# A change to a kernel

A Trainium2 kernel in raw Bass. Each change is traced through the code before it is run; then its result is given, and at the end why.

## The inputs

From the reference program:

~~~python
kernel_name = 'mk_adj_resnorm_d2_adj_r2_edbdba'
_drawn_inputs = setup_inputs
def setup_inputs(seed: int=0):
    np.random.seed(seed)
    _w = jnp.asarray
    def _rec_inputs():
        import jax
        import jax.numpy as jnp
        _gk = jax.random.key(seed)
        x = -0.0005207 + 1.001 * jax.random.normal(jax.random.fold_in(_gk, 1), (8192, 128), jnp.float32)
        _a = jax.random.bernoulli(jax.random.fold_in(_gk, 2), 0.000488281, (8192, 8192))
        _a = jnp.logical_or(_a, jnp.swapaxes(_a, -1, -2))
        _a = jnp.logical_or(_a, jnp.eye(8192, dtype=bool))
        adj = _a.astype(jnp.int32)
        return (x, adj)
    x, adj = _rec_inputs()
    def _L0_gnn_setup():
        import jax, jax.numpy as jnp
        import numpy as np
        ALPHA = 0.2
        MASK_VAL = -9000000000000000.0
        key = jax.random.key(seed)
        k1, k2, k3, k4 = jax.random.split(key, 4)
        N, Fin, Fout = (4096, 128, 128)
        h = jax.random.normal(k1, (N, Fin), dtype=jnp.float32)
        adj = jax.random.randint(k2, (N, N), 0, 2, dtype=jnp.int32)
        W = jax.random.normal(k3, (Fin, Fout), dtype=jnp.float32) * 0.06
        a = jax.random.normal(k4, (2 * Fout, 1), dtype=jnp.float32) * 0.06
        return {'h': h, 'adj': adj, 'W': W, 'a': a}
    _L0_gnn_all = _L0_gnn_setup()
    _L0_gnn_in = {k: v for k, v in _L0_gnn_all.items() if k in ('W', 'a')}
    del _L0_gnn_all
    def _L1_gnn_setup():
        import jax, jax.numpy as jnp
        import numpy as np
        N = 8192
        F_IN = 128
        F_OUT = 128
        key = jax.random.key(seed)
        k1, k2, k3 = jax.random.split(key, 3)
        x = jax.random.normal(k1, (N, F_IN), dtype=jnp.float32)
        adj = jax.random.randint(k2, (N, N), 0, 2, dtype=jnp.int32)
        stdv = np.sqrt(6.0 / (2 * F_IN + F_OUT)).astype(np.float32)
        weight = jax.random.uniform(k3, (2 * F_IN, F_OUT), dtype=jnp.float32, minval=-stdv, maxval=stdv)
        bias = jnp.zeros((F_OUT,), dtype=jnp.float32)
        return {'x': x, 'adj': adj, 'weight': weight, 'bias': bias}
    _L1_gnn_all = _L1_gnn_setup()
    _L1_gnn_in = {k: v for k, v in _L1_gnn_all.items() if k in ('weight', 'bias')}
    del _L1_gnn_all
    return {'x': x, 'adj': adj, 'L0_gnn_W': _L0_gnn_in['W'], 'L0_gnn_a': _L0_gnn_in['a'], 'L1_gnn_weight': _L1_gnn_in['weight'], 'L1_gnn_bias': _L1_gnn_in['bias']}
def setup_inputs(seed=0):
    import zlib
    import numpy as np
    out = dict(_drawn_inputs(seed))
    spreads = {'L1_gnn_bias': (0.0, 0.1)}
    factors = {}
    for name, (base, spread) in spreads.items():
        noise = np.random.default_rng([zlib.crc32(name.encode()), seed]).standard_normal(out[name].shape)
        drawn = base * np.exp(spread * noise) if base else spread * noise
        out[name] = jnp.asarray(drawn.astype(out[name].dtype))
    for name, factor in factors.items():
        out[name] = (out[name] * factor).astype(out[name].dtype)
    return out
~~~

## The kernel

This version passes the check below. Parts that the changes do not touch are left out, as marked.

~~~python
from contextlib import ExitStack
import concourse.bass as bass
from concourse import mybir
ALU = mybir.AluOpType
ACT = mybir.ActivationFunctionType
AX = mybir.AxisListType
F32 = mybir.dt.float32
BF16 = mybir.dt.bfloat16
F16 = mybir.dt.float16
F8 = mybir.dt.float8e4
U16 = mybir.dt.uint16
I32 = mybir.dt.int32
P = 128
BITS = 16
WPT = P // BITS
TPG = 2
GROUP = TPG * P
WPG = TPG * WPT
UNIT = 16
HALF = 8
MASK_SLOTS = 4
BIG = 2.0 ** 80
X_SCALE = 2.0 ** 11
E_SCALE = 2.0 ** 14
F8_ONE = 2.0 ** -9
ADJ_SLOTS = 2
RING_1 = 4
EPS = 1e-5
ALPHA = 0.2
def adj_resnorm_kernel(nc, x, adj, w0, a0, w1, b1, consts, out):
    N, F = x.shape
    NG = N // GROUP
    NJ = N // P
    UPG = NJ // UNIT
    FD = F + 1
    ROW = 2 * FD
    XB = 4
    NX = NJ // XB
    COLS = UNIT * P
    WPU = UNIT * WPG
    s_dram = nc.dram_tensor("s_rows", [NJ, P], F32, kind="Internal").ap()
    x1_dram = nc.dram_tensor("x1_rows", [N, F], F32, kind="Internal").ap()
    parts_dram = nc.dram_tensor("x1_parts", [N, ROW], F16, kind="Internal").ap()
    ctx = ExitStack()
    with ctx:
        def sb(name, shape, dt):
            return ctx.enter_context(nc.sbuf_tensor(name, shape, dt))
        def sem(name):
            return ctx.enter_context(nc.semaphore(name))
        words = sb("words", [P, NG, NJ * WPG], U16)
        factors = sb("factors", [P, 2, NJ, ROW], F16)
# ... lines 52 to 58 left out
        one = sb("one", [P, 24], F32)
# ... lines 60 to 65 left out
        rows_y = sb("rows_y", [P, TPG, F], F32)
        parts = sb("parts", [P, TPG, ROW], F16)
        stats = sb("stats", [P, TPG, 6], F32)
        mv = sb("mv", [P, TPG, 2], F32)
        wh_top = sb("wh_top", [P, NX], F32)
        ident = consts_sb[:, 0:P]
        s_col, t_col, t_big, e_col, f_col, u_col, v_col, y_col, uy_col, vy_col, e_den, f_den = \
            (cols[:, k, :] for k in range(12))
        t_max, t_top, wh_max, wh_one, neg_t, neg_ft, inv_wh, scale_e, ones, sum_x = (one[:, k:k + 1] for k in range(10))
        minus_half, inv_den, flag, var_eps, rstd = (one[:, k:k + 2] for k in range(10, 20, 2))
        nd = row_sums[:, :, 0:FD]
        hidden = row_sums[:, :, 0:F]
        exp_in = part_sums[:, :, 0:F]
        wh = words[:, NG // 2:, :].rearrange("p g w -> p (g w)").bitcast(F32)[:, 0:NJ * F]\
            .rearrange("p (j f) -> p j f", f=F)
        early = words[:, 2:NG // 2, :].rearrange("p g w -> p (g w)").bitcast(F32)
        sizes, at, early_of = dict(product=2 * UNIT * F, x_in=2 * XB * F, x_t=2 * XB * F, wq=F + 2, w_turn=P, a_sb=2,
                                   s_turn=P, sum_xb=P), 0, {}
        for name, size in sizes.items():
            early_of[name] = early[:, at:at + size]
            at += size
        product = early_of["product"].rearrange("p (k j f) -> p k j f", k=2, f=F)
        x_in = early_of["x_in"].rearrange("p (k j f) -> p k j f", k=2, f=F)
        x_t = early_of["x_t"].rearrange("p (k n) -> p k n", k=2)
        wq, w_turn, a_sb, s_turn, sum_xb = (early_of[n] for n in ("wq", "w_turn", "a_sb", "s_turn", "sum_xb"))
        ring_1 = adj_ring[:, :, :, :].rearrange("p s t c -> p (s t c)").bitcast(BF16)\
            .rearrange("p (s j r) -> p s j r", s=RING_1, j=UNIT)
        turned = pos_ring[:, 0, :, :].rearrange("p j r -> p (j r)").bitcast(F32)[:, 0:2 * TPG * P]
        acc = [ctx.enter_context(nc.psum_tensor(f"acc{k}", [P, 512], F32)) for k in range(2 * TPG)]
        pack_ps = [ctx.enter_context(nc.psum_tensor(f"pack_ps{k}", [P, 512], F32)) for k in range(2)]
        turn_ps = [ctx.enter_context(nc.psum_tensor(f"turn_ps{k}", [P, 512], F32)) for k in range(2)]
        consts_in, w0_in, a0_in, w1_in, bias_in = (sem(n) for n in "consts_in w0_in a0_in w1_in bias_in".split())
        x_in_sem = [sem("x_in0"), sem("x_in1")]
        adj_in = [sem("adj_in0"), sem("adj_in1")]
        s_row_in = [sem("s_row_in0"), sem("s_row_in1")]
        rows_in, rows1_in = sem("rows_in"), sem("rows1_in")
        parts_in = [sem(f"parts_in{k}") for k in range(NJ // HALF)]
        s_out, x1_out, parts_out, y_out = (sem(n) for n in "s_out x1_out parts_out y_out".split())
        pack_w_ok, ones_ok, half_ok, tail_ok = (sem(n) for n in "pack_w_ok ones_ok half_ok tail_ok".split())
        w_turned, w_turn_ok, wa_made, wa_ok = (sem(n) for n in "w_turned w_turn_ok wa_made wa_ok".split())
        x_turned, x_t_ok, wh_made, wh_ok, top_ok = (sem(n) for n in "x_turned x_t_ok wh_made wh_ok top_ok".split())
        s_turned, s_turn_ok, sum_x_ok, sum_xb_ok = (sem(n) for n in "s_turned s_turn_ok sum_x_ok sum_xb_ok".split())
# ... lines 108 to 111 left out
        ef_ok, product_ok, high_ok, factors_ok = (sem(n) for n in "ef_ok product_ok high_ok factors_ok".split())
        packed, words_ok, unpacked = (sem(n) for n in "packed words_ok unpacked".split())
        score_ok, pos_ok, mask_ok, mask_used, acc_done = (sem(n) for n in "score_ok pos_ok mask_ok mask_used acc_done".split())
        pos_copied, neg_added, nd_ok, flag_ok, full_ok, inv_den_ok, hidden_ok, exp_in_ok, exp_ok, elu_ok = (
            sem(n) for n in "pos_copied neg_added nd_ok flag_ok full_ok inv_den_ok hidden_ok exp_in_ok exp_ok elu_ok".split())
        y_ok, stats_ok, mv_ok, var_ok, rstd_ok, x1_ok, high_part, low_part = (
            sem(n) for n in "y_ok stats_ok mv_ok var_ok rstd_ok x1_ok high_part low_part".split())
        mask1_ok, mask1_used, acc1_done, copied1, nd1_ok, inv1_ok, mean1_ok, turned1, turned1_ok, proj1_ok, xb1_ok = (
            sem(n) for n in ("mask1_ok mask1_used acc1_done copied1 nd1_ok inv1_ok mean1_ok turned1 turned1_ok "
                             "proj1_ok xb1_ok").split())
        y1_ok, stats1_ok, mv1_ok, var1_ok, rstd1_ok, out_ok = (
            sem(n) for n in "y1_ok stats1_ok mv1_ok var1_ok rstd1_ok out_ok".split())
        x_tiles = x.rearrange("(j p) f -> p j f", p=P)
# ... lines 125 to 133 left out
        def _(sp):
            def load_adj(g, c):
                sp.wait_ge(packed, UPG * g + c + 1)
                for t in range(TPG):
                    sp.dma_start(adj_ring[:, c % ADJ_SLOTS, t, :],
                                 adj_tiles[g, t, :, :, c * COLS:(c + 1) * COLS])\
                        .then_inc(adj_in[c % ADJ_SLOTS], 16)
            def load_s(g, slot):
                sp.dma_start(s_row[:, slot, :], s_rows[g, :].partition_broadcast(P)).then_inc(s_row_in[slot], 16)
            def store_x1(g):
                sp.wait_ge(x1_ok, TPG * (g + 1))
                sp.dma_start(x1_rows[g], rows_y[:, :, :]).then_inc(x1_out, 16)
                sp.wait_ge(low_part, g + 1)
                sp.dma_start(parts_rows[g], parts[:, :, :]).then_inc(parts_out, 16)
            def load_x(g, first=False):
                if not first:
                    sp.wait_ge(y_ok, g)
                sp.dma_start(rows_x[:, :, :], x_rows[g]).then_inc(rows_in, 16)
            sp.sem_inc(packed, ADJ_SLOTS)
            sp.dma_start(consts_sb[:, :], consts).then_inc(consts_in, 16)
            sp.dma_start(wq[:, 0:F], w0).then_inc(w0_in, 16)
            sp.dma_start(a_sb, a0.rearrange("(k f) o -> f (k o)", k=2), allow_slow_non_contiguous=True).then_inc(a0_in, 16)
            for k in range(2):
                sp.dma_start(x_in[:, k], x_tiles[:, XB * k:XB * (k + 1), :]).then_inc(x_in_sem[k], 16)
            load_adj(0, 0)
            load_adj(0, 1)
            with sp.Fori(1, NX // 2) as n:
                for k in range(2):
                    sp.wait_ge(wh_made, 2 * n + k - 1)
                    sp.dma_start(x_in[:, k], x_tiles[:, bass.ds(2 * XB * n + XB * k, XB), :]).then_inc(x_in_sem[k], 16)
            sp.dma_start(w1_sb[:, :, :], w1.rearrange("(k f) o -> f k o", k=2)).then_inc(w1_in, 16)
            sp.dma_start(bias_row[:, :], b1.partition_broadcast(P)).then_inc(bias_in, 16)
            sp.wait_ge(s_turn_ok, 1)
# ... lines 167 to 173 left out
            def group(g, slot, first=False, adj_next=True, s_next=True):
                if adj_next:
                    for c in range(UPG):
                        load_adj(g + 1, c)
                if not first:
                    store_x1(g - 1)
                    load_x(g)
                if s_next:
                    sp.wait_ge(score_ok, 8 * (g + 1))
                    load_s(g + 2, slot)
# ... lines 184 to 187 left out
            group(NG - 3, 1)
            group(NG - 2, 0, s_next=False)
            group(NG - 1, 1, adj_next=False, s_next=False)
            store_x1(NG - 1)
            sp.wait_ge(mask_used, 8 * NG + MASK_SLOTS)
            for k in range(NJ // HALF):
                if k == NJ // HALF - 1:
                    sp.wait_ge(parts_out, 16 * NG)
                elif k == 0:
                    sp.wait_ge(parts_out, 16 * NG)
                sp.dma_start(factors[:, 0, HALF * k:HALF * (k + 1), :], parts_tiles[:, HALF * k:HALF * (k + 1), :])\
                    .then_inc(parts_in[k], 16)
            sp.wait_ge(x1_out, 16 * NG)
            def rows_1(g):
                sp.dma_start(rows_x[:, :, :], x1_rows[g]).then_inc(rows1_in, 16)
            def store_1(g):
                sp.wait_ge(out_ok, TPG * (g + 1))
                sp.dma_start(out_rows[g], rows_y[:, :, :]).then_inc(y_out, 16)
# ... lines 206 to 214 left out
        def _(pool):
            pool.memset(minus_half, -0.5).then_inc(half_ok, 1)
            pool.wait_ge(t_top_ok, 1)
            pool.partition_all_reduce(t_max, t_top, P, bass.bass_isa.ReduceOp.max).then_inc(t_max_ok, 1)
            pool.wait_ge(wh_one_ok, 1)
            pool.partition_all_reduce(wh_max, wh_one, P, bass.bass_isa.ReduceOp.max).then_inc(wh_max_ok, 1)
            def inverse_deviation(n, mv_sem, var_sem, rstd_sem):
                pool.wait_ge(half_ok, 1)
                pool.wait_ge(mv_sem, n)
                pool.tensor_scalar(var_eps, mv[:, :, 1], EPS, None, ALU.add).then_inc(var_sem, TPG)
                pool.wait_ge(var_sem, n)
                pool.tensor_tensor(rstd, var_eps, minus_half, ALU.pow).then_inc(rstd_sem, 1)
            with pool.Fori(TPG, TPG * NG + 1, TPG) as n:
                inverse_deviation(n, mv_ok, var_ok, rstd_ok)
            with pool.Fori(TPG, TPG * NG + 1, TPG) as n:
                inverse_deviation(n, mv1_ok, var1_ok, rstd1_ok)
        @block.scalar
        def _(act):
            act.wait_ge(consts_in, 16)
            act.activation(pack_w[:, :], consts_sb[:, P:P + WPT], ACT.Copy).then_inc(pack_w_ok, 1)
            act.wait_ge(w_turned, 1)
            act.activation(w_turn, turn_ps[0][:, 0:P], ACT.Copy).then_inc(w_turn_ok, 1)
            act.wait_ge(wa_made, 1)
            act.activation(wq[:, F:F + 2], turn_ps[1][:, 0:2], ACT.Copy).then_inc(wa_ok, 1)
            def copy_turned(n, first=False):
                for k in range(2):
                    act.wait_ge(x_turned, 2 * n + k + 1)
                    if not first:
                        act.wait_ge(wh_made, 2 * n + k - 1)
                    act.activation(x_t[:, k, :], turn_ps[k][:, :], ACT.Copy).then_inc(x_t_ok, 1)
            copy_turned(0, True)
            with act.Fori(1, NX // 2) as n:
                copy_turned(n)
            act.wait_ge(s_turned, 1)
            act.activation(s_turn[0:NJ, :], turn_ps[0][0:NJ, 0:P], ACT.Copy).then_inc(s_turn_ok, 1)
            act.activation(sum_x, pack_ps[0][:, 0:1], ACT.Copy).then_inc(sum_x_ok, 1)
            act.wait_ge(neg_ok, 2)
            act.activation(e_col, t_col, ACT.Exp, bias=neg_t).then_inc(exp_cols_ok, 1)
            act.activation(f_col, t_col, ACT.Exp, bias=neg_ft, scale=ALPHA).then_inc(exp_cols_ok, 1)
            act.wait_ge(uy_ok, 2)
            act.activation(u_col, uy_col, ACT.Exp).then_inc(exp_cols_ok, 1)
            act.activation(v_col, vy_col, ACT.Exp).then_inc(exp_cols_ok, 1)
            act.wait_ge(t_big_ok, 1)
            def scores(g, slot, h):
                act.wait_ge(mask_used, 8 * g + h + 1)
                for j in range(HALF):
                    a = act.activation(pos_ring[:, h % MASK_SLOTS, j, :], s_row[:, slot, :], ACT.Relu,
                                       bias=t_big[:, h * HALF + j:h * HALF + j + 1], scale=BIG)
                a.then_inc(score_ok, 1)
            def copy_positive(g, first=False):
                if not first:
                    act.wait_ge(elu_ok, g)
                for b in range(TPG):
                    act.wait_ge(acc_done, 3 * g + 2 * b + 1)
                    act.activation(part_sums[:, b, :], acc[2 * b][:, 0:ROW], ACT.Copy,
                                   scale=u_col[:, bass.ds(TPG * g + b, 1)]).then_inc(pos_copied, 1)
            def exponential(g):
                act.wait_ge(exp_in_ok, g + 1)
                act.activation(exp_in, exp_in, ACT.Exp).then_inc(exp_ok, 1)
            def high_parts(g, first=False):
                act.wait_ge(x1_ok, TPG * (g + 1))
                if first:
                    act.wait_ge(tail_ok, 2)
                else:
                    act.wait_ge(parts_out, 16 * g)
                act.activation(parts[:, :, 0:F], rows_y[:, :, :], ACT.Copy, scale=X_SCALE).then_inc(high_part, 1)
            def group(g, slot, loads, first=False, second=False):
                act.wait_ge(s_row_in[slot], 16 * loads)
                for h in range(8):
                    scores(g, slot, h)
                    if h == 2 and not first:
                        copy_positive(g - 1, second)
                    if h == 4 and not first:
                        exponential(g - 1)
                    if h == 7 and not first:
                        high_parts(g - 1, second)
            act.wait_ge(s_row_in[0], 16)
            for c in range(UPG):
# ... lines 293 to 295 left out
                        .then_inc(high_ok, 1)
                for h in (2 * c, 2 * c + 1):
                    scores(0, 0, h)
            group(1, 1, 1, second=True)
            with act.Fori(1, NG // 2) as n:
                group(2 * n, 0, n + 1)
                group(2 * n + 1, 1, n + 1)
            copy_positive(NG - 1)
            exponential(NG - 1)
            high_parts(NG - 1)
            def copy_sums(g, first=False):
                if first:
                    act.wait_ge(elu_ok, NG)
                else:
                    act.wait_ge(nd1_ok, g)
                act.wait_ge(acc1_done, g + 1)
                act.activation(part_sums[:, 0, :], acc[0][:, 0:ROW], ACT.Copy).then_inc(copied1, 1)
                act.wait_ge(mask1_used, UPG * (g + 1) + RING_1)
                act.activation(part_sums[:, 1, :], acc[1][:, 0:ROW], ACT.Copy).then_inc(copied1, 1)
            def copy_turned_1(g, first=False):
                act.wait_ge(turned1, g + 1)
                if not first:
                    act.wait_ge(proj1_ok, g)
                act.activation(turned, turn_ps[0][:, :], ACT.Copy).then_inc(turned1_ok, 1)
# ... lines 320 to 325 left out
        def _(pe):
# ... lines 327 to 329 left out
            pe.wait_ge(w0_in, 16)
            pe.transpose(turn_ps[0][:, 0:P], wq[:, 0:F], ident).then_inc(w_turned, 1)
            pe.wait_ge(w_turn_ok, 1)
            pe.wait_ge(a0_in, 16)
            pe.matmul(turn_ps[1][:, 0:2], w_turn, a_sb, start=True, stop=True).then_inc(wa_made, 1)
            pe.wait_ge(wa_ok, 1)
            pe.wait_ge(ones_ok, 1)
            def wh_step(n, first=False, last=False):
                for k in range(2):
                    pe.wait_ge(x_in_sem[k], 16 * (n + 1))
                    if not first:
                        pe.wait_ge(x_t_ok, 2 * n + k - 1)
                    for j in range(XB):
                        m = pe.transpose(turn_ps[k][:, j * P:(j + 1) * P], x_in[:, k, j, :], ident)
                    m.then_inc(x_turned, 1)
                for k in range(2):
                    pe.wait_ge(x_t_ok, 2 * n + k + 1)
                    if not first:
                        pe.wait_ge(wh_ok, 2 * n + k - 1)
                    for j in range(XB):
                        pe.matmul(pack_ps[0][:, 0:1], x_in[:, k, j, :], ones, start=(first and k == 0 and j == 0),
                                  stop=(last and k == 1 and j == XB - 1))
                    for j in range(XB):
                        o = (j % 2) * (F + 2)
                        m = pe.matmul(acc[2 * k + j // 2][:, o:o + F + 2], x_t[:, k, j * P:(j + 1) * P], wq,
                                      start=True, stop=True)
                    m.then_inc(wh_made, 1)
            wh_step(0, first=True)
            with pe.Fori(1, NX // 2 - 1) as n:
                wh_step(n)
            wh_step(NX // 2 - 1, last=True)
            pe.wait_ge(wh_ok, NX)
            pe.transpose(turn_ps[0][0:NJ, 0:P], s_col, ident).then_inc(s_turned, 1)
            pe.wait_ge(pack_w_ok, 1)
            pe.wait_ge(sum_x_ok, 1)
            def packable(g, c, first=False):
                pe.wait_ge(adj_in[c % ADJ_SLOTS], 32 * (UPG // ADJ_SLOTS * g + c // ADJ_SLOTS + 1))
                if not first:
                    pe.wait_ge(words_ok, UPG * g + c - 1)
            def pack(c):
                for j in range(UNIT):
                    for t in range(TPG):
                        o = (j * TPG + t) * WPT
                        low_bytes = adj_ring[:, c % ADJ_SLOTS, t, j * P:(j + 1) * P].bitcast(F8)\
                            .rearrange("p (c b) -> p c b", b=4)[:, :, 0]
                        m = pe.matmul(pack_ps[c % 2][:, o:o + WPT], low_bytes, pack_w[:, :], start=True, stop=True)
                m.then_inc(packed, 1)
# ... lines 377 to 396 left out
            def group(g, first=False, last=False):
                for c in range(UPG):
                    for h in (2 * c, 2 * c + 1):
                        if first and h % 2 == 0:
                            pe.wait_ge(factors_ok, 2 * (c + 1))
                        if h % 2 and not last:
                            packable(g + 1, c)
                        multiply(g, h, first)
                    if not last:
                        pack(c)
# ... lines 407 to 411 left out
            def multiply_1(g, c, first=False):
                pe.wait_ge(mask1_ok, UPG * g + c + 1)
                for b in range(TPG):
                    if c == 0 and not first:
                        pe.wait_ge(copied1, TPG * (g - 1) + b + 1)
                    for j in range(UNIT):
                        jj = c * UNIT + j
                        if first and b == 0 and j % HALF == 0:
                            pe.wait_ge(parts_in[jj // HALF], 16)
                        m = pe.matmul(acc[b][:, 0:ROW], ring_1[:, c, j, b * P:(b + 1) * P], factors[:, 0, jj, :],
                                      start=(jj == 0), stop=(jj == NJ - 1))
                    if c == UPG - 1 and b == 0:
                        m.then_inc(acc1_done, 1)
                m.then_inc(mask1_used, 1)
            def turn_rows(g, first=False):
                pe.wait_ge(mean1_ok, TPG * (g + 1))
                pe.wait_ge(rows1_in, 16 * (g + 1))
                if not first:
                    pe.wait_ge(turned1_ok, g)
                for k, rows in enumerate((hidden, rows_x)):
                    for b in range(TPG):
                        m = pe.transpose(turn_ps[0][:, (TPG * k + b) * P:(TPG * k + b + 1) * P], rows[:, b, :], ident)
                m.then_inc(turned1, 1)
            def project(g, first=False):
                pe.wait_ge(turned1_ok, g + 1)
                if not first:
                    pe.wait_ge(y1_ok, g)
                for b in range(TPG):
                    for k in range(2):
                        m = pe.matmul(turn_ps[1][:, b * F:(b + 1) * F],
                                      turned[:, (TPG * k + b) * P:(TPG * k + b + 1) * P], w1_sb[:, k, :],
                                      start=(k == 0), stop=(k == 1))
                m.then_inc(proj1_ok, 1)
            def group_1(g, first=False, second=False):
                for c in range(UPG):
                    multiply_1(g, c, first)
                    if c == 0 and not first:
                        turn_rows(g - 1, second)
                    if c == 1 and not first:
                        project(g - 1, second)
# ... lines 452 to 459 left out
        def _(dve):
# ... lines 461 to 464 left out
            def copy_wh(n, k):
                dve.wait_ge(wh_made, 2 * n + k + 1)
                for half in range(2):
                    bank = acc[2 * k + half][:, 0:2 * (F + 2)].rearrange("p (j f) -> p j f", j=2)
                    j0 = 2 * XB * n + XB * k + 2 * half
                    dve.tensor_copy(wh[:, bass.ds(j0, 2), :], bank[:, :, 0:F])
                    d = dve.tensor_copy(cols[:, 0:2, bass.ds(j0, 2)], bank[:, :, F:F + 2].rearrange("p j k -> p k j"))
                d.then_inc(wh_ok, 1)
                dve.wait_ge(wh_ok, 2 * n + k + 1)
                dve.tensor_reduce(wh_top[:, bass.ds(2 * n + k, 1)], wh[:, bass.ds(2 * XB * n + XB * k, XB), :], AX.XY,
                                  ALU.max, apply_absolute_value=True).then_inc(top_ok, 1)
            with dve.Fori(0, NX // 2) as n:
                for k in range(2):
                    copy_wh(n, k)
            dve.tensor_reduce(t_top, t_col, AX.X, ALU.max).then_inc(t_top_ok, 1)
            dve.wait_ge(top_ok, NX)
            dve.tensor_reduce(wh_one, wh_top[:, :], AX.X, ALU.max).then_inc(wh_one_ok, 1)
            dve.tensor_scalar(t_big, t_col, BIG, None, ALU.mult).then_inc(t_big_ok, 1)
            dve.wait_ge(sum_x_ok, 1)
            dve.tensor_scalar(sum_xb, ident, 0.0, sum_x, ALU.mult, ALU.add).then_inc(sum_xb_ok, 1)
            dve.wait_ge(t_max_ok, 1)
            dve.tensor_scalar(neg_t, t_max, -1.0, None, ALU.mult).then_inc(neg_ok, 1)
            dve.tensor_scalar(neg_ft, t_max, -ALPHA, None, ALU.mult).then_inc(neg_ok, 1)
            dve.tensor_scalar(y_col, s_col, t_max, None, ALU.add).then_inc(y_ok_col, 1)
            dve.wait_ge(y_ok_col, 1)
            dve.tensor_scalar(uy_col, y_col, 1.0 - ALPHA, 0.0, ALU.mult, ALU.min).then_inc(uy_ok, 1)
# ... lines 491 to 499 left out
            for k, (col, den) in enumerate(((e_col, e_den), (f_col, f_den))):
                dve.tensor_scalar(den, col, E_SCALE, None, ALU.mult).then_inc(den_ok, 1)
                dve.wait_ge(den_ok, k + 1)
                dve.tensor_copy(factors[:, k, :, F], den).then_inc(den_hi_ok, 1)
                dve.wait_ge(den_hi_ok, 2 * k + 1)
                dve.tensor_tensor(factors[:, k, :, ROW - 1], den, factors[:, k, :, F], ALU.subtract)\
                    .then_inc(den_hi_ok, 1)
                dve.tensor_scalar(col, col, scale_e, None, ALU.mult).then_inc(ef_ok, 1)
            def copy_words(g, c):
                dve.wait_ge(packed, UPG * g + c + 1 + ADJ_SLOTS)
                dve.tensor_copy(words[:, g, c * WPU:(c + 1) * WPU], pack_ps[c % 2][:, 0:WPU]).then_inc(words_ok, 1)
            copy_words(0, 0)
            copy_words(0, 1)
            dve.wait_ge(mean_made, 1)
            dve.tensor_scalar(mean_row[:, 0:F], turn_ps[1][:, 0:F], 1.0 / N, inv_wh, ALU.mult, ALU.mult)\
                .then_inc(mean_ok, 1)
            def unpack(g, c, ring, slot):
                src = words[:, g, c * WPU:(c + 1) * WPU].rearrange("p (j w) -> p j w", j=UNIT)
                dst = ring[:, slot, :, :].bitcast(U16)
                for k in range(BITS):
                    to = dst[:, :, k * WPG:(k + 1) * WPG]
                    if k < 14:
                        d = dve.tensor_scalar(to, src, 14 - k, 0x4000, ALU.logical_shift_left, ALU.bitwise_and)
                    else:
                        d = dve.tensor_scalar(to, src, k - 14, 0x4000, ALU.logical_shift_right, ALU.bitwise_and)
                return d
            def masks(g, c, words_count):
                dve.wait_ge(mask_used, 8 * g + 2 * c + 2)
                dve.wait_ge(words_ok, words_count)
                unpack(g, c, neg_ring, c % 2).then_inc(unpacked, 1)
                dve.wait_ge(unpacked, UPG * g + c + 1)
                halves = [(8 * g + 2 * c + k, (2 * c + k) % MASK_SLOTS, neg_ring[:, c % 2, k * HALF:(k + 1) * HALF, :])
                          for k in range(2)]
                for m, slot, neg in halves:
                    dve.wait_ge(score_ok, m + 1)
                    dve.tensor_tensor(pos_ring[:, slot, :, :], pos_ring[:, slot, :, :], neg, ALU.min)\
                        .then_inc(pos_ok, 1)
                for m, slot, neg in halves:
                    dve.wait_ge(pos_ok, m + 1)
                    dve.tensor_tensor(neg, neg, pos_ring[:, slot, :, :], ALU.subtract).then_inc(mask_ok, 1)
            def split_factors(c):
                js = slice(c * UNIT, (c + 1) * UNIT)
                for k, col in enumerate((e_col, f_col)):
                    if c:
                        dve.wait_ge(factors_ok, 2 * c - 1 + k)
                    dve.tensor_tensor(product[:, k, :, :], wh[:, js, :],
                                      col[:, js].unsqueeze(2).to_broadcast([P, UNIT, F]), ALU.mult)\
                        .then_inc(product_ok, 1)
                for k in range(2):
                    dve.wait_ge(high_ok, 2 * c + k + 1)
                    dve.tensor_tensor(factors[:, k, js, FD:FD + F], product[:, k, :, :], factors[:, k, js, 0:F],
                                      ALU.subtract).then_inc(factors_ok, 1)
            def finish_sums(g):
                for b in range(TPG):
                    dve.wait_ge(pos_copied, TPG * g + b + 1)
                    if b == 0:
                        dve.wait_ge(acc_done, 3 * g + 2)
                    else:
                        dve.wait_ge(mask_used, 8 * (g + 1) + MASK_SLOTS)
                    dve.scalar_tensor_tensor(out=row_sums[:, b, :], in0=acc[2 * b + 1][:, 0:ROW],
                                             scalar=v_col[:, bass.ds(TPG * g + b, 1)], in1=part_sums[:, b, :],
                                             op0=ALU.mult, op1=ALU.add).then_inc(neg_added, 1)
                dve.wait_ge(neg_added, TPG * (g + 1))
                dve.tensor_tensor(nd, nd, row_sums[:, :, FD:ROW], ALU.add).then_inc(nd_ok, 1)
                dve.wait_ge(nd_ok, g + 1)
                dve.tensor_scalar(flag, row_sums[:, :, F], 0.0, None, ALU.is_equal).then_inc(flag_ok, 1)
                dve.wait_ge(flag_ok, g + 1)
                for b in range(TPG):
                    dve.scalar_tensor_tensor(out=nd[:, b, :], in0=mean_row[:, :], scalar=flag[:, b:b + 1],
                                             in1=nd[:, b, :], op0=ALU.mult, op1=ALU.add).then_inc(full_ok, 1)
                dve.wait_ge(full_ok, TPG * (g + 1))
                dve.reciprocal(inv_den, row_sums[:, :, F]).then_inc(inv_den_ok, 1)
                dve.wait_ge(inv_den_ok, g + 1)
                for b in range(TPG):
                    dve.tensor_scalar(hidden[:, b, :], hidden[:, b, :], inv_den[:, b:b + 1], wh_one,
                                      ALU.mult, ALU.mult).then_inc(hidden_ok, 1)
                dve.wait_ge(hidden_ok, TPG * (g + 1))
                dve.tensor_scalar(exp_in, hidden, 0.0, None, ALU.min).then_inc(exp_in_ok, 1)
            def residual(g, first=False):
                dve.wait_ge(exp_ok, g + 1)
                dve.scalar_tensor_tensor(out=hidden, in0=hidden, scalar=0.0, in1=exp_in, op0=ALU.max, op1=ALU.add)\
                    .then_inc(elu_ok, 1)
                dve.wait_ge(elu_ok, g + 1)
                dve.wait_ge(rows_in, 16 * (g + 1))
                if not first:
                    dve.wait_ge(x1_out, 16 * g)
                dve.scalar_tensor_tensor(out=rows_y[:, :, :], in0=hidden, scalar=-1.0, in1=rows_x[:, :, :],
                                         op0=ALU.add, op1=ALU.add).then_inc(y_ok, 1)
                dve.wait_ge(y_ok, g + 1)
                statistics(g, stats_ok, mv_ok)
            def statistics(g, stats_sem, mv_sem):
                for b in range(TPG):
                    dve.bn_stats(stats[:, b, :], rows_y[:, b, :]).then_inc(stats_sem, 1)
                dve.wait_ge(ones_ok, 1)
                dve.wait_ge(stats_sem, TPG * (g + 1))
                for b in range(TPG):
                    dve.bn_aggr(mv[:, b, :], stats[:, b, :]).then_inc(mv_sem, 1)
            def normalise(g, rstd_sem, done):
                dve.wait_ge(rstd_sem, g + 1)
                for b in range(TPG):
                    dve.tensor_scalar(rows_y[:, b, :], rows_y[:, b, :], mv[:, b, 0:1], rstd[:, b:b + 1],
                                      ALU.subtract, ALU.mult).then_inc(done, 1)
            def low_parts(g):
                dve.wait_ge(high_part, g + 1)
                dve.scalar_tensor_tensor(out=parts[:, :, FD:FD + F], in0=rows_y[:, :, :], scalar=X_SCALE,
                                         in1=parts[:, :, 0:F], op0=ALU.mult, op1=ALU.subtract).then_inc(low_part, 1)
            def group(g, last=False, second=False):
                for c in range(UPG):
                    masks(g, c, UPG * g + c + 1)
                    if not (last and c >= 2):
                        copy_words(g + c // 2 if c >= 2 else g, (c + 2) % UPG)
                    if c == 0:
                        finish_sums(g - 1)
                    elif c == 1:
                        residual(g - 1, second)
                    elif c == 2:
                        normalise(g - 1, rstd_ok, x1_ok)
                    else:
                        low_parts(g - 1)
            dve.wait_ge(ef_ok, 2)
            for c in range(UPG):
                split_factors(c)
                masks(0, c, c + 1)
                copy_words(c // 2, (c + 2) % UPG)
            dve.wait_ge(exp_cols_ok, 4)
            dve.wait_ge(mean_ok, 1)
            dve.wait_ge(one_row_ok, 1)
# ... lines 627 to 630 left out
            def masks_1(g, c):
                dve.wait_ge(mask1_used, UPG * g + c + 1)
                unpack(g, c, ring_1, c).then_inc(mask1_ok, 1)
# ... lines 634 to 657 left out
            def finish_layer_0():
                finish_sums(NG - 1)
                residual(NG - 1)
                normalise(NG - 1, rstd_ok, x1_ok)
                low_parts(NG - 1)
            finish_layer_0()
            for c in range(UPG):
                masks_1(0, c)
            dve.wait_ge(bias_in, 16)
            dve.wait_ge(x1_out, 16 * NG)
            def group_1(g, first=False):
                for c in range(UPG - 1):
                    masks_1(g, c)
                means_1(g - 1, first)
                masks_1(g, UPG - 1)
                output_1(g - 1, first)
# ... lines 674 to 678 left out
def kernel(x, adj, L0_gnn_W, L0_gnn_a, L1_gnn_weight, L1_gnn_bias):
# ... lines 680 to 689 left out
    for name, a in (("x", x), ("adj", adj), ("w0", L0_gnn_W), ("a0", L0_gnn_a), ("w1", L1_gnn_weight),
# ... lines 691 to 693 left out
        args.append(nc.dram_tensor(f"in_{name}", a.shape, _mybir.dt.from_np(a.dtype), kind="ExternalInput").ap())
    args.append(nc.dram_tensor("out_0", x.shape, _mybir.dt.float32, kind="ExternalOutput").ap())
# ... lines 696 to 699 left out
~~~

## The check

Each version is built for the chip and then run in the instruction-level simulator with its race detector on. The run must end, and the outputs must be finite and agree with the reference within bounds. A version can fail by a data race, a semaphore race, a deadlock, NaN or inf, wrong values, a read of memory that it has not written, or a refusal by the build. The simulator fills memory that was never written with NaN and refuses most reads of bytes that still belong to an earlier tile. The race detector takes semaphore waits and drains, with what follows from them, as order. Queue order serves between TensorE's matmuls and transposes, except in the row-tile case below; on another engine it does not order a compute instruction's write after an earlier compute instruction's read, whatever the distance. It also counts as data races, when nothing orders them, two engines on one PSUM bank and 32-partition quadrant, reads included; two matmuls from different row tiles of one tiling mode into one bank and quadrant; and two Pool instructions in which different Q7 cores both read or both write the same 16 partitions, the cores being counted from each operand's start partition. A wait on an engine's compute instruction covers its earlier compute instructions. Most reads of SBUF or PSUM bytes last written under another tensor's name are refused, padding included.

## Change 1, to the kernel above

~~~diff
--- before.py
+++ after.py
@@ -36,6 +36,7 @@
     ROW = 2 * FD
     XB = 4
     NX = NJ // XB
+    X_SLOTS = 4
     COLS = UNIT * P
     WPU = UNIT * WPG
     s_dram = nc.dram_tensor("s_rows", [NJ, P], F32, kind="Internal").ap()
@@ -68,24 +69,26 @@
         stats = sb("stats", [P, TPG, 6], F32)
         mv = sb("mv", [P, TPG, 2], F32)
         wh_top = sb("wh_top", [P, NX], F32)
+        x_sums = sb("x_sums", [P, NX], F32)
         ident = consts_sb[:, 0:P]
         s_col, t_col, t_big, e_col, f_col, u_col, v_col, y_col, uy_col, vy_col, e_den, f_den = \
             (cols[:, k, :] for k in range(12))
         t_max, t_top, wh_max, wh_one, neg_t, neg_ft, inv_wh, scale_e, ones, sum_x = (one[:, k:k + 1] for k in range(10))
-        minus_half, inv_den, flag, var_eps, rstd = (one[:, k:k + 2] for k in range(10, 20, 2))
+        minus_half, inv_den, flag, var_eps, rstd, minus_mean, shift = (one[:, k:k + 2] for k in range(10, 24, 2))
         nd = row_sums[:, :, 0:FD]
         hidden = row_sums[:, :, 0:F]
         exp_in = part_sums[:, :, 0:F]
         wh = words[:, NG // 2:, :].rearrange("p g w -> p (g w)").bitcast(F32)[:, 0:NJ * F]\
             .rearrange("p (j f) -> p j f", f=F)
         early = words[:, 2:NG // 2, :].rearrange("p g w -> p (g w)").bitcast(F32)
-        sizes, at, early_of = dict(product=2 * UNIT * F, x_in=2 * XB * F, x_t=2 * XB * F, wq=F + 2, w_turn=P, a_sb=2,
+        sizes, at, early_of = dict(product=2 * UNIT * F, x_t=2 * XB * F, wq=F + 2, w_turn=P, a_sb=2,
                                    s_turn=P, sum_xb=P), 0, {}
         for name, size in sizes.items():
             early_of[name] = early[:, at:at + size]
             at += size
         product = early_of["product"].rearrange("p (k j f) -> p k j f", k=2, f=F)
-        x_in = early_of["x_in"].rearrange("p (k j f) -> p k j f", k=2, f=F)
+        x_in = factors[:, 1, :, :].rearrange("p j r -> p (j r)").bitcast(F32)[:, 0:X_SLOTS * XB * F]\
+            .rearrange("p (k j f) -> p k j f", k=X_SLOTS, f=F)
         x_t = early_of["x_t"].rearrange("p (k n) -> p k n", k=2)
         wq, w_turn, a_sb, s_turn, sum_xb = (early_of[n] for n in ("wq", "w_turn", "a_sb", "s_turn", "sum_xb"))
         ring_1 = adj_ring[:, :, :, :].rearrange("p s t c -> p (s t c)").bitcast(BF16)\
@@ -95,7 +98,7 @@
         pack_ps = [ctx.enter_context(nc.psum_tensor(f"pack_ps{k}", [P, 512], F32)) for k in range(2)]
         turn_ps = [ctx.enter_context(nc.psum_tensor(f"turn_ps{k}", [P, 512], F32)) for k in range(2)]
         consts_in, w0_in, a0_in, w1_in, bias_in = (sem(n) for n in "consts_in w0_in a0_in w1_in bias_in".split())
-        x_in_sem = [sem("x_in0"), sem("x_in1")]
+        x_in_sem = [sem(f"x_in{k}") for k in range(X_SLOTS)]
         adj_in = [sem("adj_in0"), sem("adj_in1")]
         s_row_in = [sem("s_row_in0"), sem("s_row_in1")]
         rows_in, rows1_in = sem("rows_in"), sem("rows1_in")
@@ -114,8 +117,8 @@
         score_ok, pos_ok, mask_ok, mask_used, acc_done = (sem(n) for n in "score_ok pos_ok mask_ok mask_used acc_done".split())
         pos_copied, neg_added, nd_ok, flag_ok, full_ok, inv_den_ok, hidden_ok, exp_in_ok, exp_ok, elu_ok = (
             sem(n) for n in "pos_copied neg_added nd_ok flag_ok full_ok inv_den_ok hidden_ok exp_in_ok exp_ok elu_ok".split())
-        y_ok, stats_ok, mv_ok, var_ok, rstd_ok, x1_ok, high_part, low_part = (
-            sem(n) for n in "y_ok stats_ok mv_ok var_ok rstd_ok x1_ok high_part low_part".split())
+        y_ok, stats_ok, mv_ok, var_ok, rstd_ok, minus_ok, shift_ok, x1_ok, high_part, low_part = (
+            sem(n) for n in "y_ok stats_ok mv_ok var_ok rstd_ok minus_ok shift_ok x1_ok high_part low_part".split())
         mask1_ok, mask1_used, acc1_done, copied1, nd1_ok, inv1_ok, mean1_ok, turned1, turned1_ok, proj1_ok, xb1_ok = (
             sem(n) for n in ("mask1_ok mask1_used acc1_done copied1 nd1_ok inv1_ok mean1_ok turned1 turned1_ok "
                              "proj1_ok xb1_ok").split())
@@ -153,14 +156,15 @@
             sp.dma_start(consts_sb[:, :], consts).then_inc(consts_in, 16)
             sp.dma_start(wq[:, 0:F], w0).then_inc(w0_in, 16)
             sp.dma_start(a_sb, a0.rearrange("(k f) o -> f (k o)", k=2), allow_slow_non_contiguous=True).then_inc(a0_in, 16)
-            for k in range(2):
+            for k in range(X_SLOTS):
                 sp.dma_start(x_in[:, k], x_tiles[:, XB * k:XB * (k + 1), :]).then_inc(x_in_sem[k], 16)
             load_adj(0, 0)
             load_adj(0, 1)
-            with sp.Fori(1, NX // 2) as n:
-                for k in range(2):
-                    sp.wait_ge(wh_made, 2 * n + k - 1)
-                    sp.dma_start(x_in[:, k], x_tiles[:, bass.ds(2 * XB * n + XB * k, XB), :]).then_inc(x_in_sem[k], 16)
+            with sp.Fori(1, NX // X_SLOTS) as n:
+                for k in range(X_SLOTS):
+                    sp.wait_ge(x_turned, X_SLOTS * (n - 1) + k + 1)
+                    sp.dma_start(x_in[:, k], x_tiles[:, bass.ds(XB * (X_SLOTS * n + k), XB), :])\
+                        .then_inc(x_in_sem[k], 16)
             sp.dma_start(w1_sb[:, :, :], w1.rearrange("(k f) o -> f k o", k=2)).then_inc(w1_in, 16)
             sp.dma_start(bias_row[:, :], b1.partition_broadcast(P)).then_inc(bias_in, 16)
             sp.wait_ge(s_turn_ok, 1)
@@ -188,12 +192,11 @@
             group(NG - 3, 1)
             group(NG - 2, 0, s_next=False)
             group(NG - 1, 1, adj_next=False, s_next=False)
-            store_x1(NG - 1)
             sp.wait_ge(mask_used, 8 * NG + MASK_SLOTS)
+            sp.wait_ge(parts_out, 16 * (NG - 1))
             for k in range(NJ // HALF):
                 if k == NJ // HALF - 1:
-                    sp.wait_ge(parts_out, 16 * NG)
-                elif k == 0:
+                    store_x1(NG - 1)
                     sp.wait_ge(parts_out, 16 * NG)
                 sp.dma_start(factors[:, 0, HALF * k:HALF * (k + 1), :], parts_tiles[:, HALF * k:HALF * (k + 1), :])\
                     .then_inc(parts_in[k], 16)
@@ -223,9 +226,13 @@
                 pool.wait_ge(mv_sem, n)
                 pool.tensor_scalar(var_eps, mv[:, :, 1], EPS, None, ALU.add).then_inc(var_sem, TPG)
                 pool.wait_ge(var_sem, n)
-                pool.tensor_tensor(rstd, var_eps, minus_half, ALU.pow).then_inc(rstd_sem, 1)
+                pool.tensor_tensor(rstd, var_eps, minus_half, ALU.pow).then_inc(rstd_sem, TPG)
             with pool.Fori(TPG, TPG * NG + 1, TPG) as n:
                 inverse_deviation(n, mv_ok, var_ok, rstd_ok)
+                pool.tensor_scalar(minus_mean, mv[:, :, 0], -1.0, None, ALU.mult).then_inc(minus_ok, TPG)
+                pool.wait_ge(minus_ok, n)
+                pool.wait_ge(rstd_ok, n)
+                pool.tensor_tensor(shift, minus_mean, rstd, ALU.mult).then_inc(shift_ok, TPG)
             with pool.Fori(TPG, TPG * NG + 1, TPG) as n:
                 inverse_deviation(n, mv1_ok, var1_ok, rstd1_ok)
         @block.scalar
@@ -241,13 +248,19 @@
                     act.wait_ge(x_turned, 2 * n + k + 1)
                     if not first:
                         act.wait_ge(wh_made, 2 * n + k - 1)
-                    act.activation(x_t[:, k, :], turn_ps[k][:, :], ACT.Copy).then_inc(x_t_ok, 1)
+                    act.activation(x_t[:, k, :], turn_ps[k][:, :], ACT.Copy,
+                                   accum_out=x_sums[:, bass.ds(2 * n + k, 1)]).then_inc(x_t_ok, 1)
+            def copy_words(g, c):
+                act.wait_ge(packed, UPG * g + c + 1 + ADJ_SLOTS)
+                act.activation(words[:, g, c * WPU:(c + 1) * WPU], pack_ps[c % 2][:, 0:WPU], ACT.Copy)\
+                    .then_inc(words_ok, 1)
             copy_turned(0, True)
             with act.Fori(1, NX // 2) as n:
                 copy_turned(n)
             act.wait_ge(s_turned, 1)
             act.activation(s_turn[0:NJ, :], turn_ps[0][0:NJ, 0:P], ACT.Copy).then_inc(s_turn_ok, 1)
-            act.activation(sum_x, pack_ps[0][:, 0:1], ACT.Copy).then_inc(sum_x_ok, 1)
+            copy_words(0, 0)
+            copy_words(0, 1)
             act.wait_ge(neg_ok, 2)
             act.activation(e_col, t_col, ACT.Exp, bias=neg_t).then_inc(exp_cols_ok, 1)
             act.activation(f_col, t_col, ACT.Exp, bias=neg_ft, scale=ALPHA).then_inc(exp_cols_ok, 1)
@@ -278,15 +291,29 @@
                 else:
                     act.wait_ge(parts_out, 16 * g)
                 act.activation(parts[:, :, 0:F], rows_y[:, :, :], ACT.Copy, scale=X_SCALE).then_inc(high_part, 1)
-            def group(g, slot, loads, first=False, second=False):
+            def next_words(g, c, last=False):
+                if not (last and c >= 2):
+                    copy_words(g + c // 2, (c + 2) % UPG)
+            def normalise(g, first=False):
+                act.wait_ge(shift_ok, TPG * (g + 1))
+                if not first:
+                    act.wait_ge(low_part, g)
+                for b in range(TPG):
+                    act.activation(rows_y[:, b, :], rows_y[:, b, :], ACT.Identity, bias=shift[:, b:b + 1],
+                                   scale=rstd[:, b:b + 1]).then_inc(x1_ok, 1)
+            def group(g, slot, loads, second=False, last=False):
                 act.wait_ge(s_row_in[slot], 16 * loads)
                 for h in range(8):
                     scores(g, slot, h)
-                    if h == 2 and not first:
+                    if h % 2:
+                        next_words(g, h // 2, last)
+                    if h == 2:
                         copy_positive(g - 1, second)
-                    if h == 4 and not first:
+                    if h == 4:
                         exponential(g - 1)
-                    if h == 7 and not first:
+                    if h == 6:
+                        normalise(g - 1, second)
+                    if h == 7:
                         high_parts(g - 1, second)
             act.wait_ge(s_row_in[0], 16)
             for c in range(UPG):
@@ -296,12 +323,17 @@
                         .then_inc(high_ok, 1)
                 for h in (2 * c, 2 * c + 1):
                     scores(0, 0, h)
+                next_words(0, c)
+            act.wait_ge(factors_ok, 2 * UPG)
             group(1, 1, 1, second=True)
-            with act.Fori(1, NG // 2) as n:
+            with act.Fori(1, NG // 2 - 1) as n:
                 group(2 * n, 0, n + 1)
                 group(2 * n + 1, 1, n + 1)
+            group(NG - 2, 0, NG // 2)
+            group(NG - 1, 1, NG // 2, last=True)
             copy_positive(NG - 1)
             exponential(NG - 1)
+            normalise(NG - 1)
             high_parts(NG - 1)
             def copy_sums(g, first=False):
                 if first:
@@ -334,34 +366,37 @@
             pe.matmul(turn_ps[1][:, 0:2], w_turn, a_sb, start=True, stop=True).then_inc(wa_made, 1)
             pe.wait_ge(wa_ok, 1)
             pe.wait_ge(ones_ok, 1)
-            def wh_step(n, first=False, last=False):
-                for k in range(2):
-                    pe.wait_ge(x_in_sem[k], 16 * (n + 1))
-                    if not first:
-                        pe.wait_ge(x_t_ok, 2 * n + k - 1)
-                    for j in range(XB):
-                        m = pe.transpose(turn_ps[k][:, j * P:(j + 1) * P], x_in[:, k, j, :], ident)
-                    m.then_inc(x_turned, 1)
-                for k in range(2):
-                    pe.wait_ge(x_t_ok, 2 * n + k + 1)
-                    if not first:
-                        pe.wait_ge(wh_ok, 2 * n + k - 1)
-                    for j in range(XB):
-                        pe.matmul(pack_ps[0][:, 0:1], x_in[:, k, j, :], ones, start=(first and k == 0 and j == 0),
-                                  stop=(last and k == 1 and j == XB - 1))
-                    for j in range(XB):
-                        o = (j % 2) * (F + 2)
-                        m = pe.matmul(acc[2 * k + j // 2][:, o:o + F + 2], x_t[:, k, j * P:(j + 1) * P], wq,
-                                      start=True, stop=True)
-                    m.then_inc(wh_made, 1)
-            wh_step(0, first=True)
-            with pe.Fori(1, NX // 2 - 1) as n:
-                wh_step(n)
-            wh_step(NX // 2 - 1, last=True)
+            def turn_x(n, k, first=False):
+                pe.wait_ge(x_in_sem[k], 16 * (n + 1))
+                if not first:
+                    pe.wait_ge(x_t_ok, X_SLOTS * n + k - 1)
+                for j in range(XB):
+                    m = pe.transpose(turn_ps[k % 2][:, j * P:(j + 1) * P], x_in[:, k, j, :], ident)
+                m.then_inc(x_turned, 1)
+            def make_wh(n, k, first=False):
+                pe.wait_ge(x_t_ok, X_SLOTS * n + k + 1)
+                if not first:
+                    pe.wait_ge(wh_ok, X_SLOTS * n + k - 1)
+                for j in range(XB):
+                    o = (j % 2) * (F + 2)
+                    m = pe.matmul(acc[2 * (k % 2) + j // 2][:, o:o + F + 2], x_t[:, k % 2, j * P:(j + 1) * P], wq,
+                                  start=True, stop=True)
+                m.then_inc(wh_made, 1)
+            def wh_steps(n, first=False, last=False):
+                for k in range(X_SLOTS):
+                    if k + 1 < X_SLOTS:
+                        turn_x(n, k + 1, first and k == 0)
+                    elif not last:
+                        turn_x(n + 1, 0)
+                    make_wh(n, k, first and k < 2)
+            turn_x(0, 0, True)
+            wh_steps(0, first=True)
+            with pe.Fori(1, NX // X_SLOTS - 1) as n:
+                wh_steps(n)
+            wh_steps(NX // X_SLOTS - 1, last=True)
             pe.wait_ge(wh_ok, NX)
             pe.transpose(turn_ps[0][0:NJ, 0:P], s_col, ident).then_inc(s_turned, 1)
             pe.wait_ge(pack_w_ok, 1)
-            pe.wait_ge(sum_x_ok, 1)
             def packable(g, c, first=False):
                 pe.wait_ge(adj_in[c % ADJ_SLOTS], 32 * (UPG // ADJ_SLOTS * g + c // ADJ_SLOTS + 1))
                 if not first:
@@ -412,7 +447,9 @@
             def multiply_1(g, c, first=False):
                 pe.wait_ge(mask1_ok, UPG * g + c + 1)
                 for b in range(TPG):
-                    if c == 0 and not first:
+                    if c == 0 and first:
+                        pe.wait_ge(neg_added if b else pos_copied, TPG * (NG - 1) + 1)
+                    elif c == 0:
                         pe.wait_ge(copied1, TPG * (g - 1) + b + 1)
                     for j in range(UNIT):
                         jj = c * UNIT + j
@@ -480,6 +517,8 @@
             dve.wait_ge(top_ok, NX)
             dve.tensor_reduce(wh_one, wh_top[:, :], AX.X, ALU.max).then_inc(wh_one_ok, 1)
             dve.tensor_scalar(t_big, t_col, BIG, None, ALU.mult).then_inc(t_big_ok, 1)
+            dve.wait_ge(x_t_ok, NX)
+            dve.tensor_reduce(sum_x, x_sums[:, :], AX.X, ALU.add).then_inc(sum_x_ok, 1)
             dve.wait_ge(sum_x_ok, 1)
             dve.tensor_scalar(sum_xb, ident, 0.0, sum_x, ALU.mult, ALU.add).then_inc(sum_xb_ok, 1)
             dve.wait_ge(t_max_ok, 1)
@@ -505,11 +544,6 @@
                 dve.tensor_tensor(factors[:, k, :, ROW - 1], den, factors[:, k, :, F], ALU.subtract)\
                     .then_inc(den_hi_ok, 1)
                 dve.tensor_scalar(col, col, scale_e, None, ALU.mult).then_inc(ef_ok, 1)
-            def copy_words(g, c):
-                dve.wait_ge(packed, UPG * g + c + 1 + ADJ_SLOTS)
-                dve.tensor_copy(words[:, g, c * WPU:(c + 1) * WPU], pack_ps[c % 2][:, 0:WPU]).then_inc(words_ok, 1)
-            copy_words(0, 0)
-            copy_words(0, 1)
             dve.wait_ge(mean_made, 1)
             dve.tensor_scalar(mean_row[:, 0:F], turn_ps[1][:, 0:F], 1.0 / N, inv_wh, ALU.mult, ALU.mult)\
                 .then_inc(mean_ok, 1)
@@ -595,7 +629,7 @@
                 for b in range(TPG):
                     dve.bn_aggr(mv[:, b, :], stats[:, b, :]).then_inc(mv_sem, 1)
             def normalise(g, rstd_sem, done):
-                dve.wait_ge(rstd_sem, g + 1)
+                dve.wait_ge(rstd_sem, TPG * (g + 1))
                 for b in range(TPG):
                     dve.tensor_scalar(rows_y[:, b, :], rows_y[:, b, :], mv[:, b, 0:1], rstd[:, b:b + 1],
                                       ALU.subtract, ALU.mult).then_inc(done, 1)
@@ -606,21 +640,16 @@
             def group(g, last=False, second=False):
                 for c in range(UPG):
                     masks(g, c, UPG * g + c + 1)
-                    if not (last and c >= 2):
-                        copy_words(g + c // 2 if c >= 2 else g, (c + 2) % UPG)
                     if c == 0:
                         finish_sums(g - 1)
                     elif c == 1:
                         residual(g - 1, second)
-                    elif c == 2:
-                        normalise(g - 1, rstd_ok, x1_ok)
-                    else:
+                    elif c == 3:
                         low_parts(g - 1)
             dve.wait_ge(ef_ok, 2)
             for c in range(UPG):
                 split_factors(c)
                 masks(0, c, c + 1)
-                copy_words(c // 2, (c + 2) % UPG)
             dve.wait_ge(exp_cols_ok, 4)
             dve.wait_ge(mean_ok, 1)
             dve.wait_ge(one_row_ok, 1)
@@ -658,11 +687,10 @@
             def finish_layer_0():
                 finish_sums(NG - 1)
                 residual(NG - 1)
-                normalise(NG - 1, rstd_ok, x1_ok)
                 low_parts(NG - 1)
-            finish_layer_0()
             for c in range(UPG):
                 masks_1(0, c)
+            finish_layer_0()
             dve.wait_ge(bias_in, 16)
             dve.wait_ge(x1_out, 16 * NG)
             def group_1(g, first=False):
~~~

### Trace

1. Hunks in order.
 - X_SLOTS=4.
 - `x_sums` is new, as are columns 20-23 of `one` (`minus_mean`, `shift`).
 - `x_in` moves from `early` to `factors[:,1]`, with four slots and four semaphores. `minus_ok` and `shift_ok` are new.
 - SP: x loads wait on `x_turned`; the last `store_x1` moves into k=7.
 - Pool: `rstd_sem` rises by TPG, and `shift` is made.
 - ACT: `accum_out`, `copy_words`, `normalise`, a wait on `factors_ok`, and the last groups unrolled.
 - PE: `turn_x`/`make_wh` are pipelined, the x-sum matmul and its wait go, and `multiply_1` gets new first waits.
 - DVE: sums `x_sums`, loses `copy_words` and layer 0's `normalise`, and runs `masks_1(0,c)` before `finish_layer_0`.

2. Numbers: NG=32, NJ=64, UPG=4, ROW=258, NX=16, WPU=256. `range(10, 24, 2)` gives seven pairs for seven names, ending at column 23 of 24. `x_in` takes 4*4*128*4 = 8192 B of the 33024 B in `factors[:,1]`.

3. Space, with hidden shapes inferred from use. words 65536, factors 66048, adj_ring 32768, pos_ring and neg_ring 16384 each: 197120. cols 3072, s_row 2048, row_sums and part_sums 4128: 206368. rows_x and rows_y 2048, parts 1032, w1 1024, mean_row 516, bias 512, consts about 544: 212044. one, stats, mv, wh_top and pack_w add about 240: 212284. `x_sums` adds 64: 212348, against about 208 KiB. The Trainium skill's SBUF page gives about 208 KiB usable on trn2. It fits by a few hundred bytes if the inferred shapes hold.

4. x pipeline, tile i=4n+k. `turn_x` writes turn bank i%2 and waits `x_t_ok` >= i-1, meaning ACT has read tile i-2. Tiles 0 and 1 skip this; their banks were freed by `w_turn_ok` and `wa_ok`. For i=4, `turn_x(1,0)` waits 3. ACT's third copy waits `wh_made` >= 1, and `make_wh(0,0)` is earlier on PE. `make_wh(i)` waits `wh_ok` >= i-1, so tile i-2 has left acc 2*(i%2) and the next bank. The last call stops at tile 15. SP's n=1..3 covers tiles 4..15 and waits `x_turned` >= 4(n-1)+k+1, exactly the transpose that last read that slot. Each slot has its own semaphore, with one load in flight.

5. Could `x_in` collide with later writes of `factors[:,1]`? DVE writes `den` and ACT the high parts after DVE has seen `wh_made` 16, and every transpose precedes that on PE. PE itself waited for each load. Ordered.

6. `x_sums`: ACT sums 512 turned columns per feature row, and 16 columns cover 8192 nodes, the same sum as the removed matmul with ones. DVE waits `x_t_ok` 16, reduces, then waits `sum_x_ok`. The Trainium skill's ScalarE page says ACTIVATE can give an accumulator output and allows PSUM operands. Removing `pe.wait_ge(sum_x_ok, 1)` is harmless because pack_ps[0] has no earlier user left.

7. Is ACT's `copy_words` a full replacement? Copies: 2, then 4 in each of groups 0..30, then 2 in group 31, which is 128. PE's pack number i waits `words_ok` >= i-1 and bank i%2 is right. Values up to 65535 are exact in fp32, and the U16 output goes to SBUF, so the narrow PSUM write rule does not apply.

8. What do those writes overlay? `early` starts at words group 2: product covers groups 2..9, x_t 10..11, wq through sum_xb 12..13; wh starts at 16. ACT first writes group 2 in `group(1, ...)` at h=5, after `act.wait_ge(factors_ok, 2 * UPG)`. DVE's eighth `factors_ok` follows all reads of wh and product and the `high_ok` waits that cover ACT's own product reads. It also follows `mean_made`, which covers wq and sum_xb. s_turn is read by the store behind `s_out`; whether the s_row loads wait on it is in left-out lines. Groups 0 and 1 overlay nothing.

9. Could the added ACT waits close a cycle? Start: PE's `packable(1,0)` needs `words_ok` 3. ACT gives it after scores 0 and 1, which need only initial `mask_used` 4. The hidden first packs are not visible. Group 0, h=5: `copy_words(1,0)` waits packed 7, pack(1,0), which follows multiply(0,1); PE's `packable(1,2)` then needs 5, met.
 Middle group g: at h=1 ACT waits pack(g,2), done after multiply(g-1,5). At h=7 it waits pack(g+1,1), after multiply(g,3), whose masks need scores only to h=3. PE's h=7 wait on 4g+6 comes after that and before multiply(g,7), and nothing ACT needs at h=7 lies beyond it.

10. `normalise(g-1)` at h=6 waits `shift_ok`, hence DVE's `residual(g-1)` after masks(g,1). That needs scores to h=3, `exp_ok` from h=4, `rows_in` 16g and `x1_out` 16(g-1). SP issued both transfers in its group g-1, the x1 store behind `x1_ok` 2(g-1) and the load also behind `low_part` g-1 from DVE's preceding group. No cycle.

11. Data around `normalise`. ACT's read of rows_y follows y_ok, stats, mv and shift. Does its write meet an earlier read? bn_stats precedes `mv_ok`; the store of g-2 precedes `residual`; ACT's previous high-part read was waited for by DVE's `low_parts`. Pool's next write of rstd, shift or minus_mean needs the next `mv_ok`, whose residual waits `x1_out`, whose store waits `x1_ok`. So ACT's reads are complete. DVE's overwrite of mv closes by the same chain. scale*y+shift with shift = -mean*rstd is the old formula. Identity with two [P,1] pointers is legal.

12. rstd counts: Pool adds TPG; ACT waits `shift_ok` 2(g+1), and DVE waits `TPG * (g + 1)` for layer 1. output_1's call is left out; the helper carries the scaling. Pool's layer 1 write of rstd follows DVE's `x1_out` 16*NG wait.

13. Layer boundary on DVE: `masks_1(0,c)` now overwrites adj_ring before the `mask_used` wait. Is PE still packing from it? masks(31,3) waited `words_ok` 128, and ACT's copy of it waited for pack(31,3). All packing reads are finished. The wait on `mask1_used` 1..4 needs an initial 4, set in left-out lines.

14. Layer boundary on PE: `multiply_1` b=0 writes acc[0] after `pos_copied` 63, which is ACT's read of acc[0] for group 31. b=1 writes acc[1] after `neg_added` 63, which is DVE's read of acc[1]. Remaining reads are of acc[2] and acc[3], untouched in layer 1. DVE reaches `finish_sums` without needing PE's layer 1 progress, so PE stopping at b=1 is released.

15. SP tail: `mask_used` 260 frees `factors[:,0]`. `parts_out` 496 covers all 31 issued stores. k=0..6 read tiles 0..55 and k=7 waits for `store_x1(31)` and 512. That store needs ACT and DVE steps which do not depend on parts_in[7]. PE waits parts_in[7] only in c=3, after `finish_sums` has been released. The last ACT `high_parts` waits 496, also met.

16. ACT's unroll: Fori(1,15) covers groups 2..29, then 30 and 31 with loads=16, matching the sixteenth load on each slot. `last=True` skips the two absent copies.

17. Weighing: no fault was found on the printed lines. The riskiest new access is ACT's write of words over product and wh, closed by `act.wait_ge(factors_ok, 2 * UPG)`. Next is DVE's early write of ring_1, closed by the `words_ok` 128 wait. Residual risks are the thin space margin, accumulator handling and hidden initial increments. The forecast is a pass.

Verdict before the run: it passes the check (chance of passing: 84 in 100).

### Result

The version passed the check.

## Why change 1 passed

A near version failed with a data race:

~~~text
PsumBankConflict: PSUM bank conflict (core 0): PE WRITE(acc0) and the earlier Activation READ(acc0) both use PSUM bank 0, partitions 0-31, and nothing orders them: the earlier instruction is Activation instruction #2395 and engine PE is only synchronized with Activation instructions through #2394.
Prior Instruction I-1249 : ACT Activation wait:S[acc_done]>=94 out=[dt.float32@part_sums_set:[[516, 128], [1, 258]]] in=[dt.float32@acc0_set:[[512, 128], [1, 258]], 0, dt.float32@cols_set+382:[[768, 128], [1, 1]], 0] func=ActivationFunctionType.Copy  update:S[pos_copied]++1
[cut]
~~~

From that version to this one:

~~~diff
--- before.py
+++ after.py
@@ -448,5 +448,7 @@
                 pe.wait_ge(mask1_ok, UPG * g + c + 1)
                 for b in range(TPG):
-                    if c == 0 and not first:
+                    if c == 0 and first:
+                        pe.wait_ge(neg_added if b else pos_copied, TPG * (NG - 1) + 1)
+                    elif c == 0:
                         pe.wait_ge(copied1, TPG * (g - 1) + b + 1)
                     for j in range(UNIT):
~~~

The place most easily broken is the layer boundary. DVE now runs `masks_1(0, c)` before `finish_layer_0()`, so `pe.wait_ge(mask1_ok, UPG * g + c + 1)` no longer implies that group 31's sums have been read. In the kernel before the change, `finish_layer_0()` came first. Its `pos_copied` and `neg_added` waits on DVE then stood behind every `mask1_ok`.

The new first-trip wait replaces that. For b=0, `pos_copied` 63 (2*31+1) is ACT's read of acc[0]. For b=1, `neg_added` 63 is DVE's read of acc[1]. acc[2] and acc[3] are not written in layer 1.

The near version lacks exactly these lines. Its message names ACT's Activation with `wait:S[acc_done]>=94`, and 3*31+1 = 94, so it is `copy_positive(NG - 1)`, b=0, reading `acc0`. PE was synchronized only through #2394, one short of #2395.

The deciding rule is the check's: two engines on one PSUM bank and quadrant need an order. The Trainium skill's PSUM page says the same of the chip, where it raises `PSUM_COLLISION`. The near version failed at acc0. A conflict on acc1 was not shown by its run.

The trace in hindsight. The forecast was right. Step 14 decided it: it pairs `pos_copied` 63 with acc[0] and `neg_added` 63 with acc[1], and shows that DVE gets there without PE's layer 1 progress. Step 15 shows that the late parts load closes no cycle. The pass settles the thin space margin in step 3 as far as the build goes, and, in the simulator, the accumulator doubt that step 17 names. Steps 3, 8, 9, 12 and 13 rested partly on left-out lines: hidden shapes, the s_row store, the first packs, `output_1` and the initial `mask1_used`. Step 17 ranked the `words` overlay as riskiest; no run tested that wait's removal.

To carry over. When a producer's work is moved ahead of a block whose waits also ordered another engine's last PSUM reads, check that the first write to each bank of the next phase is still ordered behind that bank's final reader.
